# Start-up warm-up matmuls on the tensor engine, now paced by the progress of the first tile's gathers

A Trainium2 kernel in raw Bass, reviewed for correctness before it was run.

## The reference

~~~python
import numpy as np
import jax
import jax.numpy as jnp
def _softmax(x, axis=-1):
    return jax.nn.softmax(x, axis=axis)
def _gelu(x):
    return jax.nn.gelu(x, approximate=True)
def _silu(x):
    return jax.nn.silu(x)
def _sigmoid(x):
    return jax.nn.sigmoid(x)
def _layernorm(x, axis=-1, eps=1e-05):
    m = jnp.mean(x, axis=axis, keepdims=True)
    v = jnp.var(x, axis=axis, keepdims=True)
    return (x - m) / jnp.sqrt(v + eps)
def _scatter_add(tgt, idx, src, axis=0):
    return tgt.at[idx].add(src)
def _segment_sum(src, seg, n):
    return jax.ops.segment_sum(src, seg, n)
kernel_name = 'mk_dlrm_tower_d1_rec_r8_5aebca'
def setup_inputs(seed: int=0):
    np.random.seed(seed)
    _w = jnp.asarray
    def _rec_inputs():
        import jax
        import jax.numpy as jnp
        _tk = jax.random.key(seed)
        dense_ctx = jax.random.normal(jax.random.fold_in(_tk, 190), (2048, 16), jnp.float32)
        ids = jnp.stack([jax.random.randint(jax.random.fold_in(_tk, 200 + f), (2048,), 0, v, jnp.int32) for f, v in enumerate([1250, 1250, 125000, 125000, 12500, 125000, 125000, 125000, 1250, 12500, 12500, 12500, 12500, 12500, 1000, 1000, 125000, 12500, 1000, 1000, 1250, 12500, 1250, 12500, 12500, 1250, 125000, 125000, 1250, 1250, 12500, 12500, 12500, 125000, 125000, 1250, 125000, 1250, 1250])], axis=1)
        tbl_0 = 0.05 * jax.random.normal(jax.random.fold_in(_tk, 500 + 0), (1250, 16), jnp.float32)
        tbl_1 = 0.05 * jax.random.normal(jax.random.fold_in(_tk, 500 + 1), (1250, 16), jnp.float32)
        tbl_2 = 0.05 * jax.random.normal(jax.random.fold_in(_tk, 500 + 2), (125000, 16), jnp.float32)
        tbl_3 = 0.05 * jax.random.normal(jax.random.fold_in(_tk, 500 + 3), (125000, 16), jnp.float32)
        tbl_4 = 0.05 * jax.random.normal(jax.random.fold_in(_tk, 500 + 4), (12500, 16), jnp.float32)
        tbl_5 = 0.05 * jax.random.normal(jax.random.fold_in(_tk, 500 + 5), (125000, 16), jnp.float32)
        tbl_6 = 0.05 * jax.random.normal(jax.random.fold_in(_tk, 500 + 6), (125000, 16), jnp.float32)
        tbl_7 = 0.05 * jax.random.normal(jax.random.fold_in(_tk, 500 + 7), (125000, 16), jnp.float32)
        tbl_8 = 0.05 * jax.random.normal(jax.random.fold_in(_tk, 500 + 8), (1250, 16), jnp.float32)
        tbl_9 = 0.05 * jax.random.normal(jax.random.fold_in(_tk, 500 + 9), (12500, 16), jnp.float32)
        tbl_10 = 0.05 * jax.random.normal(jax.random.fold_in(_tk, 500 + 10), (12500, 16), jnp.float32)
        tbl_11 = 0.05 * jax.random.normal(jax.random.fold_in(_tk, 500 + 11), (12500, 16), jnp.float32)
        tbl_12 = 0.05 * jax.random.normal(jax.random.fold_in(_tk, 500 + 12), (12500, 16), jnp.float32)
        tbl_13 = 0.05 * jax.random.normal(jax.random.fold_in(_tk, 500 + 13), (12500, 16), jnp.float32)
        tbl_14 = 0.05 * jax.random.normal(jax.random.fold_in(_tk, 500 + 14), (1000, 16), jnp.float32)
        tbl_15 = 0.05 * jax.random.normal(jax.random.fold_in(_tk, 500 + 15), (1000, 16), jnp.float32)
        tbl_16 = 0.05 * jax.random.normal(jax.random.fold_in(_tk, 500 + 16), (125000, 16), jnp.float32)
        tbl_17 = 0.05 * jax.random.normal(jax.random.fold_in(_tk, 500 + 17), (12500, 16), jnp.float32)
        tbl_18 = 0.05 * jax.random.normal(jax.random.fold_in(_tk, 500 + 18), (1000, 16), jnp.float32)
        tbl_19 = 0.05 * jax.random.normal(jax.random.fold_in(_tk, 500 + 19), (1000, 16), jnp.float32)
        tbl_20 = 0.05 * jax.random.normal(jax.random.fold_in(_tk, 500 + 20), (1250, 16), jnp.float32)
        tbl_21 = 0.05 * jax.random.normal(jax.random.fold_in(_tk, 500 + 21), (12500, 16), jnp.float32)
        tbl_22 = 0.05 * jax.random.normal(jax.random.fold_in(_tk, 500 + 22), (1250, 16), jnp.float32)
        tbl_23 = 0.05 * jax.random.normal(jax.random.fold_in(_tk, 500 + 23), (12500, 16), jnp.float32)
        tbl_24 = 0.05 * jax.random.normal(jax.random.fold_in(_tk, 500 + 24), (12500, 16), jnp.float32)
        tbl_25 = 0.05 * jax.random.normal(jax.random.fold_in(_tk, 500 + 25), (1250, 16), jnp.float32)
        tbl_26 = 0.05 * jax.random.normal(jax.random.fold_in(_tk, 500 + 26), (125000, 16), jnp.float32)
        tbl_27 = 0.05 * jax.random.normal(jax.random.fold_in(_tk, 500 + 27), (125000, 16), jnp.float32)
        tbl_28 = 0.05 * jax.random.normal(jax.random.fold_in(_tk, 500 + 28), (1250, 16), jnp.float32)
        tbl_29 = 0.05 * jax.random.normal(jax.random.fold_in(_tk, 500 + 29), (1250, 16), jnp.float32)
        tbl_30 = 0.05 * jax.random.normal(jax.random.fold_in(_tk, 500 + 30), (12500, 16), jnp.float32)
        tbl_31 = 0.05 * jax.random.normal(jax.random.fold_in(_tk, 500 + 31), (12500, 16), jnp.float32)
        tbl_32 = 0.05 * jax.random.normal(jax.random.fold_in(_tk, 500 + 32), (12500, 16), jnp.float32)
        tbl_33 = 0.05 * jax.random.normal(jax.random.fold_in(_tk, 500 + 33), (125000, 16), jnp.float32)
        tbl_34 = 0.05 * jax.random.normal(jax.random.fold_in(_tk, 500 + 34), (125000, 16), jnp.float32)
        tbl_35 = 0.05 * jax.random.normal(jax.random.fold_in(_tk, 500 + 35), (1250, 16), jnp.float32)
        tbl_36 = 0.05 * jax.random.normal(jax.random.fold_in(_tk, 500 + 36), (125000, 16), jnp.float32)
        tbl_37 = 0.05 * jax.random.normal(jax.random.fold_in(_tk, 500 + 37), (1250, 16), jnp.float32)
        tbl_38 = 0.05 * jax.random.normal(jax.random.fold_in(_tk, 500 + 38), (1250, 16), jnp.float32)
        _rk = jax.random.fold_in(_tk, 7)
        W_top1 = 0.0606339 * jax.random.normal(jax.random.fold_in(_tk, 801), (272, 512), jnp.float32)
        W_top2 = 0.0441942 * jax.random.normal(jax.random.fold_in(_tk, 802), (512, 256), jnp.float32)
        W_top3 = 0.0625 * jax.random.normal(jax.random.fold_in(_tk, 803), (256, 1), jnp.float32)
        b_top1 = jnp.zeros((512,), jnp.float32)
        b_top2 = jnp.zeros((256,), jnp.float32)
        return (dense_ctx, ids, tbl_0, tbl_1, tbl_2, tbl_3, tbl_4, tbl_5, tbl_6, tbl_7, tbl_8, tbl_9, tbl_10, tbl_11, tbl_12, tbl_13, tbl_14, tbl_15, tbl_16, tbl_17, tbl_18, tbl_19, tbl_20, tbl_21, tbl_22, tbl_23, tbl_24, tbl_25, tbl_26, tbl_27, tbl_28, tbl_29, tbl_30, tbl_31, tbl_32, tbl_33, tbl_34, tbl_35, tbl_36, tbl_37, tbl_38, W_top1, b_top1, W_top2, b_top2, W_top3)
    dense_ctx, ids, tbl_0, tbl_1, tbl_2, tbl_3, tbl_4, tbl_5, tbl_6, tbl_7, tbl_8, tbl_9, tbl_10, tbl_11, tbl_12, tbl_13, tbl_14, tbl_15, tbl_16, tbl_17, tbl_18, tbl_19, tbl_20, tbl_21, tbl_22, tbl_23, tbl_24, tbl_25, tbl_26, tbl_27, tbl_28, tbl_29, tbl_30, tbl_31, tbl_32, tbl_33, tbl_34, tbl_35, tbl_36, tbl_37, tbl_38, W_top1, b_top1, W_top2, b_top2, W_top3 = _rec_inputs()
    def _L0_rec_setup():
        import jax, jax.numpy as jnp
        import numpy as np
        B, F0, D = (256, 39, 16)
        LAYER_SIZES = [128, 128, 128]
        key = jax.random.key(seed)
        ks = jax.random.split(key, 1 + 2 * len(LAYER_SIZES))
        inputs = jax.random.normal(ks[0], (B, F0, D), dtype=jnp.float32)
        out = {'inputs': inputs}
        field_nums = [F0]
        for i, size in enumerate(LAYER_SIZES):
            fk = field_nums[-1]
            fan_in = F0 * fk
            scale = np.sqrt(2.0 / (fan_in + size)).astype(np.float32)
            out[f'w{i}'] = jax.random.normal(ks[1 + 2 * i], (F0, fk, size), dtype=jnp.float32) * scale
            out[f'b{i}'] = jnp.zeros((size,), dtype=jnp.float32)
            field_nums.append(size // 2)
        return out
    _L0_rec_all = _L0_rec_setup()
    _L0_rec_in = {k: v for k, v in _L0_rec_all.items() if k in ('w0', 'w1', 'w2', 'b0', 'b1', 'b2')}
    del _L0_rec_all
    return {'dense_ctx': dense_ctx, 'ids': ids, 'tbl_0': tbl_0, 'tbl_1': tbl_1, 'tbl_2': tbl_2, 'tbl_3': tbl_3, 'tbl_4': tbl_4, 'tbl_5': tbl_5, 'tbl_6': tbl_6, 'tbl_7': tbl_7, 'tbl_8': tbl_8, 'tbl_9': tbl_9, 'tbl_10': tbl_10, 'tbl_11': tbl_11, 'tbl_12': tbl_12, 'tbl_13': tbl_13, 'tbl_14': tbl_14, 'tbl_15': tbl_15, 'tbl_16': tbl_16, 'tbl_17': tbl_17, 'tbl_18': tbl_18, 'tbl_19': tbl_19, 'tbl_20': tbl_20, 'tbl_21': tbl_21, 'tbl_22': tbl_22, 'tbl_23': tbl_23, 'tbl_24': tbl_24, 'tbl_25': tbl_25, 'tbl_26': tbl_26, 'tbl_27': tbl_27, 'tbl_28': tbl_28, 'tbl_29': tbl_29, 'tbl_30': tbl_30, 'tbl_31': tbl_31, 'tbl_32': tbl_32, 'tbl_33': tbl_33, 'tbl_34': tbl_34, 'tbl_35': tbl_35, 'tbl_36': tbl_36, 'tbl_37': tbl_37, 'tbl_38': tbl_38, 'W_top1': W_top1, 'b_top1': b_top1, 'W_top2': W_top2, 'b_top2': b_top2, 'W_top3': W_top3, 'L0_rec_w0': _L0_rec_in['w0'], 'L0_rec_w1': _L0_rec_in['w1'], 'L0_rec_w2': _L0_rec_in['w2'], 'L0_rec_b0': _L0_rec_in['b0'], 'L0_rec_b1': _L0_rec_in['b1'], 'L0_rec_b2': _L0_rec_in['b2']}
def reference(dense_ctx, ids, tbl_0, tbl_1, tbl_2, tbl_3, tbl_4, tbl_5, tbl_6, tbl_7, tbl_8, tbl_9, tbl_10, tbl_11, tbl_12, tbl_13, tbl_14, tbl_15, tbl_16, tbl_17, tbl_18, tbl_19, tbl_20, tbl_21, tbl_22, tbl_23, tbl_24, tbl_25, tbl_26, tbl_27, tbl_28, tbl_29, tbl_30, tbl_31, tbl_32, tbl_33, tbl_34, tbl_35, tbl_36, tbl_37, tbl_38, W_top1, b_top1, W_top2, b_top2, W_top3, L0_rec_w0, L0_rec_w1, L0_rec_w2, L0_rec_b0, L0_rec_b1, L0_rec_b2):
    import jax
    import jax.numpy as jnp
    def _L0_rec_ref(inputs, w0, w1, w2, b0, b1, b2):
        import jax, jax.numpy as jnp
        import numpy as np
        B, F0, D = (256, 39, 16)
        LAYER_SIZES = [128, 128, 128]
        x0 = inputs
        xk = inputs
        params = [(w0, b0), (w1, b1), (w2, b2)]
        n_layers = len(params)
        direct = []
        for idx, (W, b) in enumerate(params):
            z = jnp.einsum('bhd,bkd,hks->bsd', x0, xk, W) + b[None, :, None]
            z = jax.nn.relu(z)
            if idx != n_layers - 1:
                half = z.shape[1] // 2
                xk = z[:, :half, :]
                direct.append(z[:, half:, :])
            else:
                direct.append(z)
        logit = jnp.sum(jnp.concatenate(direct, axis=1), axis=-1)
        return logit
    e = jnp.stack([tbl_0[ids[:, 0]], tbl_1[ids[:, 1]], tbl_2[ids[:, 2]], tbl_3[ids[:, 3]], tbl_4[ids[:, 4]], tbl_5[ids[:, 5]], tbl_6[ids[:, 6]], tbl_7[ids[:, 7]], tbl_8[ids[:, 8]], tbl_9[ids[:, 9]], tbl_10[ids[:, 10]], tbl_11[ids[:, 11]], tbl_12[ids[:, 12]], tbl_13[ids[:, 13]], tbl_14[ids[:, 14]], tbl_15[ids[:, 15]], tbl_16[ids[:, 16]], tbl_17[ids[:, 17]], tbl_18[ids[:, 18]], tbl_19[ids[:, 19]], tbl_20[ids[:, 20]], tbl_21[ids[:, 21]], tbl_22[ids[:, 22]], tbl_23[ids[:, 23]], tbl_24[ids[:, 24]], tbl_25[ids[:, 25]], tbl_26[ids[:, 26]], tbl_27[ids[:, 27]], tbl_28[ids[:, 28]], tbl_29[ids[:, 29]], tbl_30[ids[:, 30]], tbl_31[ids[:, 31]], tbl_32[ids[:, 32]], tbl_33[ids[:, 33]], tbl_34[ids[:, 34]], tbl_35[ids[:, 35]], tbl_36[ids[:, 36]], tbl_37[ids[:, 37]], tbl_38[ids[:, 38]]], axis=1)
    z = _L0_rec_ref(e, L0_rec_w0, L0_rec_w1, L0_rec_w2, L0_rec_b0, L0_rec_b1, L0_rec_b2)
    z = z.reshape(z.shape[0], -1)
    h = jnp.concatenate([z, dense_ctx], axis=1)
    h = jnp.maximum(h @ W_top1 + b_top1, 0.0)
    h = jnp.maximum(h @ W_top2 + b_top2, 0.0)
    y = h @ W_top3
    return y
_drawn_inputs = setup_inputs
def setup_inputs(seed=0):
    import zlib
    import numpy as np
    out = dict(_drawn_inputs(seed))
    spreads = {'b_top1': (0.0, 2.0),
     'b_top2': (0.0, 2.0),
     'L0_rec_b0': (0.0, 0.346),
     'L0_rec_b1': (0.0, 0.527),
     'L0_rec_b2': (0.0, 0.8)}
    factors = {'tbl_0': 8.0,
     'tbl_1': 8.0,
     'tbl_2': 8.0,
     'tbl_3': 8.0,
     'tbl_4': 8.0,
     'tbl_5': 8.0,
     'tbl_6': 8.0,
     'tbl_7': 8.0,
     'tbl_8': 8.0,
     'tbl_9': 8.0,
     'tbl_10': 8.0,
     'tbl_11': 8.0,
     'tbl_12': 8.0,
     'tbl_13': 8.0,
     'tbl_14': 8.0,
     'tbl_15': 8.0,
     'tbl_16': 8.0,
     'tbl_17': 8.0,
     'tbl_18': 8.0,
     'tbl_19': 8.0,
     'tbl_20': 8.0,
     'tbl_21': 8.0,
     'tbl_22': 8.0,
     'tbl_23': 8.0,
     'tbl_24': 8.0,
     'tbl_25': 8.0,
     'tbl_26': 8.0,
     'tbl_27': 8.0,
     'tbl_28': 8.0,
     'tbl_29': 8.0,
     'tbl_30': 8.0,
     'tbl_31': 8.0,
     'tbl_32': 8.0,
     'tbl_33': 8.0,
     'tbl_34': 8.0,
     'tbl_35': 8.0,
     'tbl_36': 8.0,
     'tbl_37': 8.0,
     'tbl_38': 8.0,
     'L0_rec_w0': 8.0,
     'L0_rec_w1': 6.219,
     'L0_rec_w2': 4.701,
     'dense_ctx': 8.0}
    for name, (base, spread) in spreads.items():
        noise = np.random.default_rng([zlib.crc32(name.encode()), seed]).standard_normal(out[name].shape)
        drawn = base * np.exp(spread * noise) if base else spread * noise
        out[name] = jnp.asarray(drawn.astype(out[name].dtype))
    for name, factor in factors.items():
        out[name] = (out[name] * factor).astype(out[name].dtype)
    return out
~~~

## The kernel before

This version passed the check below.

Parts that the change does not touch are left out, as marked.

~~~python
import concourse.bass as bass
from concourse import mybir
from contextlib import ExitStack
F32 = mybir.dt.float32
F32R = mybir.dt.float32r
I32 = mybir.dt.int32
ALU = mybir.AluOpType
ACT = mybir.ActivationFunctionType
BATCH, NF, D, S, K1 = 2048, 39, 16, 128, 64
DENSE, H1, H2 = 16, 512, 256
GAP = 32
DX = 3 * GAP
TB = 128
TILES = BATCH // TB
DC = 4
CPT = D // DC
N = DC * TB
R2 = 2 * NF
FORMS = NF * (NF + 1) // 2
R0 = 128
FULL0 = FORMS // R0
T0 = FULL0 + 1
REST = FORMS - FULL0 * R0
PARTS = 3
REST0 = (PARTS - 1) * GAP + REST
LOWS = slice(0, REST)
ROWS = slice(2 * GAP, 2 * GAP + NF)
assert 0 < REST <= GAP
T1 = 20
PAIRS = T1 // 2
PRE = 4
WARM = 37
L1B, L2, STEPS = PAIRS - PRE, PAIRS, 2 * PAIRS
KIND = "GVPVGPVGVPVGVGVGVGVP"
SPL = [k for k in range(STEPS) if KIND[k] != "P"]
PLAIN = [k for k in range(STEPS) if KIND[k] == "P"]
NS = len(SPL)
PRING, HRING = 4, 4
XSLOTS = PAIRS + PRE
TRANSPOSE_AT, X2_AT = 0, 3
SUM_AT = [3, 5, 7, 9, 11, 13, 15]
SQUARE_AT = [6, 7, 10, 12, 14, 16, 18]
CONTRACT_AT = [6, 8, 10, 12, 14, 16, 19]
REST_AT = 17
DIRECT0_AT, UPPER0_AT, LOWER0_AT, RELU2_AT, DIRECT1_AT, RELU1_AT = 2, 3, 4, 5, 8, 8
HIGH_AT, FULL_AT, LOW_AT = 15, 17, 18
FOLD0A_AT, FOLD0_AT, FOLD1A_AT, FOLD1_AT = 14, (12, 14, 16, 18), 8, (6, 8, 10, 12)
FOLDS = 5
COL1 = (0, 1, 0, 2)
AUX = 1 + T0
SCRATCH = 4
SINGLE = 2 * PRE + 3
TURN = [(i + PRE) % PAIRS for i in range(PAIRS)]
SINGLE_STEPS = [k for k in range(STEPS) if TURN[k % PAIRS] == SINGLE // 2]
assert all(k in SPL for k in SINGLE_STEPS)
CHUNKS = TILES * CPT
D0, D1 = slice(0, DC), slice(DC, D)
NEXT_IDS_AT = (2, 0)
GATHERS = [[1, 2, 3, 5, 9, 14, 16, 18, 19], [1, 2, 3, 5, 6, 8, 9, 10],
           [1, 2, 3, 5, 6, 9, 10, 12, 14, 16, 18, 19], [1, 2, 3, 5, 6, 8, 9, 10, 18, 19]]
ORDER = [(-1, k) for k in range(L1B, L2)] + [(i, k) for i in range(CHUNKS) for k in range(STEPS)
                                             if not (i == CHUNKS - 1 and L1B <= k < L2)]
def counts(kinds):
    table, n = {}, 0
    for i in range(-1, CHUNKS):
        for k in range(STEPS):
            n += KIND[k] in kinds and (i, k) in STEPSET
            table[i, k] = n
    return table
STEPSET = set(ORDER)
STEP, SPLITS, ONPOOL, ONDVE, PLAINS, STORED = (counts(kinds) for kinds in ("GVP", "GV", "G", "V", "P", "GP"))
STORED_STEPS = [o for o in ORDER if KIND[o[1]] != "V"]
SPLIT_STEPS = [o for o in ORDER if KIND[o[1]] != "P"]
def upto(T, ref, table, c, k):
    i = CPT * ref + c
    per = table[2 * CPT - 1, STEPS - 1] - table[CPT - 1, STEPS - 1]
    return T * per + table[i, k] - ref * per
def p_slot(ref, c, k):
    return (STORED[CPT * ref + c, k] - 1) % PRING
def h_slot(ref, c, k):
    return (SPLITS[CPT * ref + c, k] - 1) % HRING
def p_user(ref, c, k):
    n = STORED[CPT * ref + c, k] - 1 - PRING
    return None if n < 0 else (STORED_STEPS[n][0] - CPT * ref, STORED_STEPS[n][1])
def h_user(ref, c, k):
    n = SPLITS[CPT * ref + c, k] - 1 - HRING
    return None if n < 0 else (SPLIT_STEPS[n][0] - CPT * ref, SPLIT_STEPS[n][1])
READS = AUX - 1
PER = dict(aux=AUX * CPT, reads=READS * CPT)
def x_slot(chunk, p):
    return PRE * (chunk % 2) + p if p < PRE else PRE + p
def field(t, j):
    return NF - 1 if t == SINGLE else 2 * t + j - (2 if t > SINGLE else 0)
def fills(T, c, p):
    return 2 * T + c // 2 + 1 if p < PRE else CPT * T + c + 1
def build(nc, ids, tables, x0_dram, sel0_d, inc_d, w0a_d, w0b_d, w1_d, w2_d, b_d, dense_d, wt1_d, wx_d, bt1_d, wt2_d, bt2_d,
          wt3_d, out):
    ctx = ExitStack()
    with ctx:
        def sb(name, shape, dt=F32):
            return ctx.enter_context(nc.sbuf_tensor(name, shape, dt))
        def pb(name, shape):
            return ctx.enter_context(nc.psum_tensor(name, shape, F32))
        def sem(name):
            return ctx.enter_context(nc.semaphore(name))
        ids_sb = sb("ids_sb", [TB, TILES, NF], I32)
        idx = sb("idx", [TB, NF], I32)
        emb = sb("emb", [TB, NF, D])
        emb_h = sb("emb_h", [TB, NF, D], F32R)
        emb2 = sb("emb2", [TB, D, 2, NF])
        x2 = sb("x2", [R2, N], F32R)
        sel0 = sb("sel0", [128, 2 * N], F32R)
        rows = sb("rows", [ROWS.stop, N])
        sq = sb("sq", [R0, 2, N])
        sqx = sb("sqx", [REST0, N], F32R)
        xb = sb("xb", [128, XSLOTS, 2, N])
        P = sb("P", [128, PRING, 2, N])
        Ph = sb("Ph", [128, HRING, 2, N], F32R)
        Pl = sb("Pl", [128, HRING, 2, N], F32R)
        w0 = sb("w0", [R0, FULL0, S])
        w0x = sb("w0x", [REST0, S], F32R)
        wp = sb("wp", [128, len(PLAIN), 2, S])
        wh = sb("wh", [128, NS, 2, S], F32R)
        wl = sb("wl", [128, NS, 2, S], F32R)
        bias = sb("bias", [S, 3])
        dense0 = sb("dense0", [DX, 2 * N], F32R)
        dir0 = sb("dir0", [128, CPT, N])
        dir1 = sb("dir1", [128, CPT - 1, N])
        feat = sb("feat", [128, 2, BATCH])
        ident = sb("ident", [128, 128])
        wt3 = sb("wt3", [128, H2 // 128])
        bt1 = sb("bt1", [128, H1 // 128])
        bt2 = sb("bt2", [128, H2 // 128])
        rows_sb, rest_sq = rows[ROWS, :], rows[LOWS, :]
        xflat = xb[:, :, :, :].rearrange("p q j n -> p (q j n)")
        at = [0]
        def stage(rows, a, b):
            at[0] += a * b
            return xflat[0:rows, at[0] - a * b:at[0]].rearrange("p (a b) -> p a b", b=b)
        sel = sel0[0:R2, 0:T0 * R0].rearrange("p (t r) -> p t r", r=R0)
        sel0_st, inc = stage(R2, T0, R0), stage(R0, T0, NF)
        w0a_st, w0b_st = stage(R0, T0, S), stage(R0, T0, S)
        assert at[0] + NS * 2 * S <= XSLOTS * 2 * N
        at[0] = XSLOTS * 2 * N - NS * 2 * S
        assert at[0] >= 2 * PRE * 2 * N
        w_st = stage(128, NS, 2 * S).rearrange("p q (j m) -> p q j m", j=2)
        xt = xb[:, :, :, :].rearrange("p q j n -> p (q j) n")
        wt1 = xt[:, 0:2, :]
        wt2 = xt[:, 2:4, :].rearrange("p a (b n) -> p (a b) n", n=H2)
        wx_st = xt[0:DX, 4, :]
        dense_st = xt[0:DX, 16:20, :].rearrange("p t n -> p (t n)")
        y_sb = xt[0:1, 12:16, :].rearrange("p t n -> p (t n)")
        h1 = xt[:, 20:28, :].rearrange("p (u m) n -> p u m n", u=2)
        h2 = xt[:, 8:12, :].rearrange("p (u m) n -> p u m n", u=2)
        W1_SLOTS = (0, 4, 5, 6)
        assert SPL[0] == 0 and all(L1B <= SPL[q] < L2 for q in W1_SLOTS[1:])
        W1_PARTS = ((slice(0, 1), slice(0, 256)), (slice(4, 7), slice(256, 1024)))
        wt1_flat = wt1.rearrange("p t n -> p (t n)")
        wx = emb_h[0:DX, :, :].rearrange("p f d -> p (f d)")[:, 0:H1]
        def wt1_part(w, t, m):
            q, j = divmod(t * (H1 // 128) + m, 2)
            return w[:, W1_SLOTS[q], j, :]
        def wt1_cols(w, slots):
            return w[:, slots].rearrange("p q j m -> p (q j m)")
        ps = pb("ps", [128, 8, N])
        z1_ps = ps[:, 0:2, :]
        z2_ps = ps[:, 2, :]
        z0_ps = ps[:, 3:5, :]
        aux_ps = ps[:, 5, :]
        p_ps = ps[:, 6:8, :]
        early_ps = [(ps[:, 6, :], ps[:, 7, :], aux_ps, ps[:, 7, :], aux_ps, ps[:, 7, :], aux_ps),
                    (ps[:, 2, :], ps[:, 1, :], aux_ps, ps[:, 1, :], aux_ps, ps[:, 1, :], aux_ps)]
        m1_ps, m2_ps, m3_ps = ps[:, 4:8, :], ps[:, 0:2, :], ps[:, 3, :]
        ids_in = sem("ids_in")
        weights_in = sem("weights_in")
        parts_made = sem("parts_made")
        weights_made = sem("weights_made")
        incident = sem("incident")
        idx_ready = sem("idx_ready")
        gathered = sem("gathered")
        emb_high = sem("emb_high")
        emb_low = sem("emb_low")
        emb_full = sem("emb_full")
        first_high = sem("first_high")
        first_full = sem("first_full")
        first_low = sem("first_low")
        first_x = sem("first_x")
        settled = sem("settled")
        aux_ready = sem("aux_ready")
        aux_read = sem("aux_read")
        rows_ready = sem("rows_ready")
        rows_written = sem("rows_written")
        rows_settled = sem("rows_settled")
        xb_in = [sem(f"xb_in_{q}") for q in range(XSLOTS)]
        products = sem("products")
        rounded = sem("rounded")
        low_dve = sem("low_dve")
        low_pool = sem("low_pool")
        plain_done = sem("plain_done")
        split_done = sem("split_done")
        rest_high = sem("rest_high")
        rest_square = sem("rest_square")
        rest_ready = sem("rest_ready")
        squares_done = sem("squares_done")
        xk1_ready = sem("xk1_ready")
        xk2_ready = sem("xk2_ready")
        xk1_upper = sem("xk1_upper")
        xk2_upper = sem("xk2_upper")
        z0_read = sem("z0_read")
        z1_read = sem("z1_read")
        z2_read = sem("z2_read")
        folds0 = sem("folds0")
        folds1 = sem("folds1")
        dense_in = sem("dense_in")
        mlp_in = sem("mlp_in")
        mlp_high = sem("mlp_high")
        mlp_low = sem("mlp_low")
        dense_high = sem("dense_high")
        dense_low = sem("dense_low")
        feat_high = sem("feat_high")
        feat_low = sem("feat_low")
        m1_ready = sem("m1_ready")
        m1_read = sem("m1_read")
        m2_ready = sem("m2_ready")
        m2_read = sem("m2_read")
        m3_ready = sem("m3_ready")
        m3_read = sem("m3_read")
        out_done = sem("out_done")
        block = ctx.enter_context(nc.Block())
        def dram_pair(k):
            p = TURN[k % PAIRS]
            return (w1_d if k < L2 else w2_d)[:, 2 * p:2 * p + 2, :]
        n_loads = 8 + STEPS
        all_steps, all_splits = len(ORDER), len(SPLIT_STEPS)
        chunks = TILES * CPT
        blocks = BATCH // N
        lo, hi = slice(0, K1), slice(K1, S)
        FREED = (0, 1, 2, 3)
        def feat_slot(s):
            return (all_splits + FREED[s]) % HRING
        def ring_left(s):
            return all_splits - HRING + 1 + FREED[s]
        dense = (dense0[:, :], sel0[0:DX, :])
        def feat_block(s):
            return feat[:, :, s * N:(s + 1) * N]
        @block.sync
        def _(sp):
            sp.dma_start(ids_sb[:, :, :], ids.rearrange("(t p) f -> p t f", p=TB)).then_inc(ids_in, 16)
            for dst, src in ((w0a_st, w0a_d), (w0b_st, w0b_d), (inc, inc_d), (sel0_st, sel0_d),
                             (bias[:, :], b_d), (wt3[:, :], wt3_d), (bt1[:, :], bt1_d), (bt2[:, :], bt2_d)):
                sp.dma_start(dst, src).then_inc(weights_in, 16)
            for q, k in enumerate(SPL):
                sp.dma_start(w_st[:, q], dram_pair(k)).then_inc(weights_in, 16)
            for q, k in enumerate(PLAIN):
                sp.dma_start(wp[:, q], dram_pair(k)).then_inc(weights_in, 16)
            def write_rows(T, c):
                sp.wait_ge(rows_ready, T * CPT + c + 1)
                sp.dma_start(x0_dram[c % SCRATCH, 0:NF, :], rows_sb).then_inc(rows_written, 16)
                sp.wait_ge(rows_written, 16 * (T * CPT + c + 1))
                sp.sem_inc(rows_settled, 1)
            def spread(c, p):
                q = x_slot(c, p)
# ... lines 263 to 274 left out
                sp.wait_ge(products, p - PRE + 1)
                spread(0, p)
            for p in range(PRE):
                sp.wait_ge(products, PAIRS - PRE + p + 1)
                spread(1, p)
            def tile(T, ref, last=False):
                for c in range(CPT):
                    if not (last and c >= 2):
                        write_rows(T, c + 2)
                    if last and c == CPT - 1:
                        continue
                    for i, p in enumerate(TURN):
                        if last and c == 2 and p < PRE:
                            continue
                        sp.wait_ge(products, upto(T, ref, STEP, c, L2 + i))
                        spread(c + 2 if p < PRE else c + 1, p)
            with sp.Fori(0, TILES - 1) as T:
                tile(T, 1)
            tile(TILES - 1, TILES - 1, last=True)
            sp.wait_ge(products, STEP[CHUNKS - 2, STEPS - 1])
            sp.dma_start(wt1, wt1_d[0:256, :].rearrange("(t p) n -> p t n", p=128)).then_inc(mlp_in, 16)
            sp.dma_start(wt2, wt2_d.rearrange("(t p) n -> p t n", p=128)).then_inc(mlp_in, 16)
            sp.dma_start(wx_st, wx_d).then_inc(mlp_in, 16)
            sp.wait_ge(products, STEP[CHUNKS - 1, L2 + 1])
            sp.dma_start(dense_st, dense_d).then_inc(dense_in, 16)
            sp.wait_ge(m3_read, BATCH // N)
            sp.dma_start(out.rearrange("(a n) o -> a (n o)", a=1), y_sb).then_inc(out_done, 16)
            sp.wait_ge(out_done, 16)
        @block.gpsimd
        def _(pool):
            pool.memset(ident[:, :], 0.0).then_inc(idx_ready, 1)
            pool.wait_ge(idx_ready, 1)
            pool.affine_select(out=ident[:, :], in_=ident[:, :], compare_op=ALU.not_equal, fill=1.0, base=0,
                               pattern=[[-1, 128]], channel_multiplier=1).then_inc(idx_ready, 1)
            pool.wait_ge(ids_in, 16)
            def take_ids(T):
                pool.sem_inc(settled, 1)
                pool.tensor_copy(idx[:, :], ids_sb[:, bass.ds(T, 1), :].rearrange("p a f -> p (a f)"))\
                    .then_inc(idx_ready, 1)
                pool.wait_ge(idx_ready, T + 3)
                pool.sem_inc(settled, 1)
            def gather(f):
                pool.indirect_dma_start(emb[:, f, :], None, tables[f],
                                        bass.IndirectOffsetOnAxis(ap=idx[:, f:f + 1], axis=0))\
                    .then_inc(gathered, 16)
            def low(T, ref, c, k):
                pool.wait_ge(rounded, upto(T, ref, SPLITS, c, k))
                pool.tensor_tensor(Pl[:, h_slot(ref, c, k)], P[:, p_slot(ref, c, k)], Ph[:, h_slot(ref, c, k)],
                                   ALU.subtract).then_inc(low_pool, 1)
            def rest_low(T, chunk):
                pool.wait_ge(rest_high, T * CPT + chunk + 1)
                pool.wait_ge(rest_square, T * CPT + chunk + 1)
                pool.tensor_tensor(sqx[LOWS, :], rest_sq, sqx[LOWS, :], ALU.subtract).then_inc(rest_ready, 1)
            def low_emb(T):
                pool.wait_ge(emb_high, T + 1)
                pool.tensor_tensor(emb2[:, :, 1, :], emb[:, :, :].rearrange("p f d -> p d f"),
                                   emb_h[:, :, :].rearrange("p f d -> p d f"),
                                   ALU.subtract).then_inc(emb_low, 1)
            def fold(buf, col, done, T, stage, last, half):
                if stage:
                    pool.wait_ge(done, FOLDS * T + stage)
                if stage == 0:
                    o_, x, y = buf[:, 1], buf[:, 0], buf[:, 1]
                elif stage == 1:
                    o_, x, y = buf[:, last], buf[:, half], buf[:, last]
                elif stage == 2:
                    o_, x, y = buf[:, last], buf[:, 1], buf[:, last]
                elif stage == 3:
                    o_, x, y = buf[:, last, N // 2:], buf[:, last, :N // 2], buf[:, last, N // 2:]
                else:
                    o_ = feat[:, col, bass.ds(T * TB, TB)]
                    x, y = buf[:, last, N // 2:N // 2 + TB], buf[:, last, N // 2 + TB:]
                pool.tensor_tensor(o_, x, y, ALU.add).then_inc(done, 1)
            def fold0(T, stage):
                fold(dir0, 0, folds0, T, stage, 3, 2)
            def fold1(T, stage):
                fold(dir1, 1, folds1, T, stage, 2, 0)
            take_ids(0)
            for f in range(NF):
                gather(f)
            def next_ids(T):
                pool.wait_ge(emb_full, T)
                pool.wait_ge(emb_low, T)
                take_ids(T)
            next_ids(1)
            early, early2 = 11, 18
            for f in range(early):
                gather(f)
            for k in range(L1B, L2):
                if KIND[k] == "G":
                    low(0, 0, -1, k)
            for f in range(early, early2):
                gather(f)
            def tile(T, ref, fields, first=False, last=False):
                todo = [list(f) for f in fields]
                for c in range(CPT):
                    for k in range(STEPS):
                        if KIND[k] == "G" and (CPT * ref + c, k) in STEPSET:
                            low(T, ref, c, k)
                        if k == REST_AT and not (last and c >= 2):
                            rest_low(T, c + 2)
                        if (c, k) == NEXT_IDS_AT and todo[2]:
                            next_ids(T + 2)
                        part = min(c, 1) if (c, k) < NEXT_IDS_AT else 2
                        n = GATHERS[c].count(k) + (first and c == 0 and k in FOLD1_AT)
                        for f in todo[part][:n]:
                            gather(f)
                        todo[part] = todo[part][n:]
                        if c == 0 and not first and k in FOLD1_AT:
                            if k == FOLD1_AT[0]:
                                pool.wait_ge(z2_read, T * CPT)
                            fold1(T - 1, FOLD1_AT.index(k) + 1)
                        if c == 2 and k == FOLD1A_AT:
                            pool.wait_ge(z2_read, T * CPT + 2)
                            fold1(T, 0)
                        if c == 1 and k == FOLD0A_AT:
                            pool.wait_ge(z0_read, T * CPT + 2)
                            pool.wait_ge(z1_read, T * CPT + 2)
                            fold0(T, 0)
                        if c == CPT - 1 and k in FOLD0_AT:
                            if k == FOLD0_AT[0]:
                                pool.wait_ge(z0_read, T * CPT + CPT)
                                pool.wait_ge(z1_read, T * CPT + CPT)
                            fold0(T, FOLD0_AT.index(k) + 1)
                        if c == 1 and k == LOW_AT and not last:
                            low_emb(T + 1)
            late, soon = len(GATHERS[0]), len(GATHERS[1])
            cut = NF - late - soon
            assert sum(map(len, GATHERS)) == NF
            start, middle, rest = range(0, cut), range(cut, cut + late), range(cut + late, NF)
            assert cut + late - early2 == len(GATHERS[0]) + len(FOLD1_AT)
            tile(0, 0, (range(early2, cut + late), rest, start), first=True)
            with pool.Fori(1, TILES - 2) as T:
                tile(T, 1, (middle, rest, start))
            tile(TILES - 2, TILES - 2, (middle, rest, ()))
            tile(TILES - 1, TILES - 1, ((), (), ()), last=True)
            pool.wait_ge(z2_read, chunks)
            for stage in range(1, FOLDS):
                fold1(TILES - 1, stage)
        @block.scalar
        def _(act):
            act.wait_ge(weights_in, 16 * n_loads)
            act.activation(sel, sel0_st, ACT.Copy).then_inc(parts_made, 1)
            act.activation(wh[:, :, :, :], w_st, ACT.Copy).then_inc(parts_made, 1)
            act.wait_ge(weights_made, 3)
            act.activation(w0x[:, :], w0b_st[0:REST0, FULL0], ACT.Copy).then_inc(parts_made, 1)
            def high_emb(T):
                act.wait_ge(gathered, (T + 1) * (16 * NF))
                act.activation(emb_h[:, :, :], emb[:, :, :], ACT.Copy).then_inc(emb_high, 1)
            def full_emb(T):
                act.activation(emb2[:, :, 0, :], emb[:, :, :].rearrange("p f d -> p d f"), ACT.Copy)\
                    .then_inc(emb_full, 1)
            def copy_x(T, number):
                act.wait_ge(aux_ready, T * PER["aux"] + number + 1)
                act.activation(rows_sb, aux_ps[0:NF], ACT.Copy).then_inc(rows_ready, 1)
                act.activation(x2[:, :], aux_ps[0:R2], ACT.Copy).then_inc(aux_read, 1)
            def square(T, number, t, bank=aux_ps):
                act.wait_ge(aux_ready, T * PER["aux"] + number + 1)
                act.activation(sq[:, t % 2, :], bank, ACT.Square).then_inc(aux_read, 1)
            def rest_squares(T, chunk, number, bank=aux_ps):
                act.wait_ge(aux_ready, T * PER["aux"] + number + 1)
# ... lines 436 to 454 left out
            def part(x, d):
                return x[:, :, d].rearrange("p f d -> p d f")
            act.wait_ge(gathered, 16 * NF)
            act.activation(emb_h[:, :, D0], emb[:, :, D0], ACT.Copy).then_inc(first_high, 1)
            act.activation(emb2[:, D0, 0, :], part(emb, D0), ACT.Copy).then_inc(first_full, 1)
            act.activation(emb_h[:, :, D1], emb[:, :, D1], ACT.Copy).then_inc(emb_high, 1)
            act.wait_ge(aux_ready, 1)
            act.activation(x2[:, :], aux_ps[0:R2], ACT.Copy).then_inc(first_x, 1)
            act.activation(rows_sb, aux_ps[0:NF], ACT.Copy).then_inc(rows_ready, 1)
            act.wait_ge(rows_ready, 1)
            act.sem_inc(aux_read, 1)
            square(0, 2, 0, early_ps[0][1])
            rest_squares(0, 0, 1, early_ps[0][0])
# ... lines 468 to 588 left out
        def _(dve):
# ... lines 590 to 597 left out
            dve.wait_ge(incident, 1)
            dve.scalar_tensor_tensor(out=w0[0:NF, 0, :], in0=aux_ps[0:NF, 0:S], scalar=-0.5, in1=w0a_st[0:NF, 0, :],
                                     op0=ALU.mult, op1=ALU.add).then_inc(weights_made, 1)
            def product(T, ref, c, k):
# ... lines 602 to 690 left out
            with dve.Fori(1, TILES - 1) as T:
                tile(T, 1)
            tile(TILES - 1, TILES - 1, last=True)
            def low_feat(s):
                dve.wait_ge(split_done, ring_left(s))
                dve.wait_ge(feat_high, s + 1)
                dve.tensor_tensor(Pl[:, feat_slot(s)], feat_block(s), Ph[:, feat_slot(s)], ALU.subtract).then_inc(feat_low, 1)
            def low_dense(i):
                r = slice(GAP, 2 * GAP)
                dve.wait_ge(dense_high, i + 1)
                dve.tensor_tensor(dense[i][r], dense_st[r, i * 2 * N:(i + 1) * 2 * N], dense[i][r], ALU.subtract)\
                    .then_inc(dense_low, 1)
            low_dense(0)
            low_feat(0)
            low_dense(1)
            for s in range(1, blocks):
                low_feat(s)
        @block.tensor
        def _(pe):
            def transposes(quarter):
                for d in range(DC):
                    m = pe.transpose(aux_ps[0:R2, d * TB:(d + 1) * TB],
                                     emb2[:, quarter * DC + d, :, :].rearrange("p a f -> p (a f)"), ident[:, :])
                m.then_inc(aux_ready, 1)
            def sums(t, bank=aux_ps):
                r = R0 if t < FULL0 else REST0
                pe.matmul(bank[0:r], sel[:, t, 0:r], x2[:, :], start=True, stop=True)\
                    .then_inc(aux_ready, 1)
            def contract0(t, bank, start, stop):
                if t < FULL0:
                    m = pe.matmul(z0_ps[:, bank], w0[:, t, :], sq[:, t % 2, :], start=start, stop=stop)
                else:
                    m = pe.matmul(z0_ps[:, bank], w0x[:, :], sqx[:, :], start=start, stop=stop)
                if stop:
                    m.then_inc(squares_done, 1)
            def z_of(c, k):
                return z1_ps[:, c % 2] if k < L1B else z1_ps[:, (c + 1) % 2] if k < L2 else z2_ps
            def plain(T, ref, c, k, stop):
                pe.wait_ge(products, upto(T, ref, STEP, c, k))
                for j in range(2):
                    m = pe.matmul(z_of(c, k), wp[:, PLAIN.index(k), j, :], P[:, p_slot(ref, c, k), j, :],
                                  start=k in (L1B, L2) and j == 0, stop=stop and j == 1)
                m.then_inc(plain_done, 1)
            def high(T, ref, c, k):
                q, twice = SPL.index(k), k in SINGLE_STEPS
                pe.wait_ge(rounded, upto(T, ref, SPLITS, c, k))
                for j in range(2):
                    for i, w in enumerate((wh,) if twice and j else (wh, wl)):
                        pe.matmul(z_of(c, k), w[:, q, j, :], Ph[:, h_slot(ref, c, k), j, :],
                                  start=k in (L1B, L2) and i + j == 0, stop=False)
            def low(T, ref, c, k, stop):
                q = SPL.index(k)
                if KIND[k] == "G":
                    pe.wait_ge(low_pool, upto(T, ref, ONPOOL, c, k))
                else:
                    pe.wait_ge(low_dve, upto(T, ref, ONDVE, c, k))
                for j in range(2):
                    m = pe.matmul(z_of(c, k), wh[:, q, j, :], Pl[:, h_slot(ref, c, k), j, :], start=False,
                                  stop=stop and j == 1)
                m.then_inc(split_done, 1)
            def contract(T, ref, c, k, late):
                group_end = k in (L1B - 1, STEPS - 1)
                if KIND[k] == "P":
                    plain(T, ref, c, k, group_end and not late)
                else:
                    high(T, ref, c, k)
                if late:
                    low(T, ref, *late, group_end and KIND[k] == "P")
                if KIND[k] == "P":
                    return None
                if group_end:
                    low(T, ref, c, k, True)
                    return None
                return c, k
            pe.wait_ge(weights_in, 16 * n_loads)
            pe.wait_ge(weights_made, 1)
            for t in range(T0):
                rows = slice(0, R0 if t < FULL0 else REST)
                m = pe.matmul(aux_ps[0:NF, 0:S], inc[rows, t, :], w0a_st[rows, t, :], start=t == 0, stop=t == T0 - 1)
            m.then_inc(incident, 1)
            for i in range(WARM):
                pe.matmul(z1_ps[:, 0], wp[:, 0, 0, :], wp[:, 0:2].rearrange("p q j m -> p (q j m)"), start=True, stop=True)
            pe.wait_ge(weights_made, 5)
            pe.wait_ge(parts_made, 1)
            pe.wait_ge(idx_ready, 2)
            pe.wait_ge(first_full, 1)
            pe.wait_ge(first_low, 1)
            late = None
            for g in range(2):
                if g:
                    pe.wait_ge(weights_made, 8)
                    pe.wait_ge(emb_full, 1)
                    pe.wait_ge(emb_low, 1)
                transposes(g)
                if g:
                    pe.wait_ge(aux_read, READS + 1)
                else:
                    pe.wait_ge(first_x, 1)
                for i, t in enumerate((FULL0, 0, 1)):
                    if i == 2 and not g:
                        pe.wait_ge(aux_read, 1)
                    sums(t, early_ps[g][i])
                for t in range(FULL0):
                    if g and t < PRE:
                        late = contract(0, 0, -1, L1B + t, late)
                    pe.wait_ge(aux_read, READS * g + 2 + t)
                    contract0(t, g, t == 0, False)
                    if t + 2 < FULL0:
                        sums(t + 2, early_ps[g][t + 3])
                pe.wait_ge(rest_ready, g + 1)
                contract0(FULL0, g, False, True)
            assert not late
            def tile(T, ref, first=False, last=False):
                late = None
                for c in range(CPT):
                    no0 = last and c >= 2
                    for k in range(STEPS):
                        number = AUX * (c + 2)
                        aux = T * PER["reads"] + READS * (c + 2)
                        if k == TRANSPOSE_AT and not no0:
                            pe.wait_ge(emb_full, T + 1 + (c + 2) // CPT)
                            pe.wait_ge(emb_low, T + 1 + (c + 2) // CPT)
                            pe.wait_ge(aux_read, aux)
                            pe.wait_ge(rest_square, T * CPT + c + 2)
                            transposes((c + 2) % CPT)
                        if k in CONTRACT_AT and not no0:
                            t, opens = CONTRACT_AT.index(k), k == min(CONTRACT_AT)
                            if opens:
                                pe.wait_ge(products, upto(T, ref, STEP, c, L1B - 1))
                            if t < FULL0:
                                pe.wait_ge(aux_read, aux + 2 + t)
                            else:
                                pe.wait_ge(rest_ready, T * CPT + c + 3)
                            contract0(t, c % 2, opens, t == T0 - 1)
                        if k in SUM_AT and not no0:
                            t = SUM_AT.index(k)
                            pe.wait_ge(aux_read, aux + 1 + t)
                            sums(t)
                        if (CPT * ref + c, k) not in STEPSET:
                            continue
                        if k == L2:
                            pe.wait_ge(z2_read, T * CPT + c)
                        late = contract(T, ref, c, k, late)
                assert not late
            tile(0, 0, first=True)
            with pe.Fori(1, TILES - 1) as T:
                tile(T, 1)
            tile(TILES - 1, TILES - 1, last=True)
            pe.wait_ge(mlp_low, 3)
            for s in range(blocks + 2):
                if s < blocks:
                    pe.wait_ge(dense_low, s // 2 + 1)
                    pe.wait_ge(feat_low, s + 1)
                    for m in range(H1 // 128):
                        if s:
                            pe.wait_ge(m1_read, 4 * (s - 1) + m + 1)
                        o_, ms = m1_ps[:, m, :], slice(m * 128, (m + 1) * 128)
                        pe.matmul(o_, wx[:, ms], dense[s // 2][:, s % 2 * N:(s % 2 + 1) * N], start=True, stop=False)
                        for t in range(2):
                            for w, x in ((wh, Ph), (wl, Ph), (wh, Pl)):
                                i = pe.matmul(o_, wt1_part(w, t, m), x[:, feat_slot(s), t, :], start=False, stop=t == 1 and x is Pl)
# ... lines 852 to 869 left out
def kernel(**inputs):
# ... lines 871 to 873 left out
    a = {k: np.ascontiguousarray(v) for k, v in inputs.items()}
    sel0 = np.zeros((2, NF, T0, R0), np.float32)
    inc = np.zeros((R0, T0, NF), np.float32)
    w = a["L0_rec_w0"]
    w0a = np.zeros((R0, T0, S), w.dtype)
    w0b = np.zeros((R0, T0, S), w.dtype)
    for e in range(FORMS):
        offset, i = divmod(e, NF)
        j = (i + offset) % NF
        t, r0 = divmod(e, R0)
        for r in ([r0] if t < FULL0 else [r0 + GAP * part for part in range(PARTS)]):
# ... lines 885 to 909 left out
    names = list(arrays)
    for f in range(NF):
        arrays[f"tbl_{f}"] = a[f"tbl_{f}"]
    nc = bacc.Bacc("TRN2", target_bir_lowering=False, num_devices=1)
    ap = {k: nc.dram_tensor(f"{k}_in", v.shape, mybir.dt.from_np(v.dtype), kind="ExternalInput").ap()
          for k, v in arrays.items()}
    out = nc.dram_tensor("y_out", (BATCH, 1), F32, kind="ExternalOutput").ap()
    x0_dram = nc.dram_tensor("x0_dram", (SCRATCH, NF, N), F32, kind="Internal").ap()
    build(nc, ap["ids"], [ap[f"tbl_{f}"] for f in range(NF)], x0_dram, *[ap[k] for k in names[1:]], out)
    return run_bass_kernel_spmd(nc, [{f"{k}_in": v for k, v in arrays.items()}], core_ids=[0]).results[0]["y_out"]
~~~

## The change

While the Pool queue issues the 39 embedding gathers of the first tile, the tensor engine has only dummy matmuls to run, and its clock falls back if it goes idle before the real work begins. Instead of 37 dummy matmuls in one burst, the kernel now spreads 36 over the gather phase. Pool raises a new semaphore `issued` after every third gather, and the tensor engine waits for the next value before each group of three. The array should then still be warm when the first transposes can start.

~~~diff
--- before.py
+++ after.py
@@ -28,9 +28,9 @@
 assert 0 < REST <= GAP
 T1 = 20
 PAIRS = T1 // 2
 PRE = 4
-WARM = 37
+PACE = 3
 L1B, L2, STEPS = PAIRS - PRE, PAIRS, 2 * PAIRS
 KIND = "GVPVGPVGVPVGVGVGVGVP"
 SPL = [k for k in range(STEPS) if KIND[k] != "P"]
 PLAIN = [k for k in range(STEPS) if KIND[k] == "P"]
@@ -177,8 +177,9 @@
         weights_made = sem("weights_made")
         incident = sem("incident")
         idx_ready = sem("idx_ready")
         gathered = sem("gathered")
+        issued = sem("issued")
         emb_high = sem("emb_high")
         emb_low = sem("emb_low")
         emb_full = sem("emb_full")
         first_high = sem("first_high")
@@ -351,8 +352,10 @@
                 fold(dir1, 1, folds1, T, stage, 2, 0)
             take_ids(0)
             for f in range(NF):
                 gather(f)
+                if f % PACE == PACE - 1:
+                    pool.sem_inc(issued, 1)
             def next_ids(T):
                 pool.wait_ge(emb_full, T)
                 pool.wait_ge(emb_low, T)
                 take_ids(T)
@@ -767,9 +770,11 @@
             for t in range(T0):
                 rows = slice(0, R0 if t < FULL0 else REST)
                 m = pe.matmul(aux_ps[0:NF, 0:S], inc[rows, t, :], w0a_st[rows, t, :], start=t == 0, stop=t == T0 - 1)
             m.then_inc(incident, 1)
-            for i in range(WARM):
+            for i in range(PACE, NF):
+                if i % PACE == 0:
+                    pe.wait_ge(issued, i // PACE)
                 pe.matmul(z1_ps[:, 0], wp[:, 0, 0, :], wp[:, 0:2].rearrange("p q j m -> p (q j m)"), start=True, stop=True)
             pe.wait_ge(weights_made, 5)
             pe.wait_ge(parts_made, 1)
             pe.wait_ge(idx_ready, 2)
~~~

## The check

The check is the build for the chip, then a run in the instruction-level simulator with its race detector on. The run must end, and the outputs must be finite and agree with the reference within bounds. The ways it can end:

A. it passes
B. a data race: two accesses to the same memory (SBUF, PSUM or DRAM) that nothing orders, a PSUM bank conflict among them
C. a semaphore race: a wait that different increments can meet, or an increment or clear that is not ordered with a wait and can change what the wait sees
D. deadlock or hang: instructions wait on each other for ever, whether the build finds the cycle, the simulator stops, or the run times out
E. NaN or inf turns up in an output or on the way
F. wrong values: finite, but they differ from the reference by more than the check allows
G. a read of memory that was never written or still holds another tile's data, or an access out of bounds
H. the build refuses the kernel: no space, an operand or instruction that the hardware rules do not allow, or a check of the builder such as low-precision accumulation
I. the chip stops the program with an error

## The review, before the run

**Counts on `issued`.** Pool increments when `f % PACE == PACE - 1`, so at f = 2, 5, …, 38, which is 13 increments. The tensor engine runs `for i in range(PACE, NF)`, i = 3…38, and waits at i = 3, 6, …, 36 for values 1…12. Every wait can be met and the thirteenth increment is spare. Both loops are unrolled Python outside any `Fori`, so nothing repeats per tile. The later gather loops (`early`, `early2`, `tile`) do not touch the semaphore.

**Semaphore race.** `issued` has one writer, the Pool sequencer, through `pool.sem_inc(issued, 1)` in program order. It has one reader and is never cleared here. The waits are `>=` on a rising count, so increments that run ahead do no harm. A sequencer increment does not mean that the preceding gather has landed, but no data rests on this one. The dummy matmuls read `wp`, and real use of `emb` still goes through `gathered`, as in `act.wait_ge(gathered, 16 * NF)`. Gather completions go to `gathered` in sixteens, so the two kinds of increment are not mixed.

**Deadlock.** The new edge runs from Pool to the tensor engine. Before the gathers, Pool waits only on its own `idx_ready` (memset 1, `affine_select` 2, `take_ids(0)` copy 3, against `T + 3` = 3) and on `ids_in` from the first sync DMA. Neither depends on the tensor engine. The first Pool waits that could, `next_ids(1)` on `emb_full` and `emb_low`, come after all 13 increments. The matmuls that raise `incident` precede the paced loop, so the vector engine's chain to `weights_made` is not held up by it. No cycle.

**PSUM.** The dummies write `z1_ps[:, 0]`, bank 0. The setup product uses `aux_ps`, bank 5. The early squares phase uses banks 6, 7 and 5, then 2, 1 and 5, with `z0_ps` in 3 and 4. In the code shown, the first real user of bank 0 is `contract(0, 0, -1, L1B + t, late)`, later on the same in-order engine, and it opens with `start=True`. Nobody reads the dummy results. Spreading them in time meets no other engine in that bank, because a reader must wait for a real group to finish.

**SBUF.** `wp` is complete before the loop: `pe.wait_ge(weights_in, 16 * n_loads)` with `n_loads` = 28, and the sync queue issues 8 + 14 + 6 = 28 loads. `wp` is not staged in `xb` and has no later writer in the code shown. In the code shown, reuse of the `xb` staging by `spread` still hangs on `products`.

**Ordering lost.** None. The removed burst raised no semaphore, so no consumer counted on the number 37. The change only adds order, and a delayed tensor engine is safe because its consumers wait on semaphores.

**Shapes and build.** The matmul call is unchanged: 128 columns of stationary operand, 512 of moving, one bank of fp32. `sem_inc` is already used on Pool, sync and scalar queues. Semaphores total 69 with the new one (14 of them `xb_in`), against the 256 that the Trainium skill's overview page gives per core, of which some are reserved. `WARM` has no other use in the code shown.

**Numerics.** No value that reaches the output changes.

**Least trusted place.** The `pool.sem_inc` directly behind an indirect DMA. The visible earlier uses follow a wait or stand before a copy. If the increment were folded into the DMA's completion, its order would be lost; nothing in the code suggests that.

A 94%, B 1%, C 2%, D 1%, E 0.3%, F 0.5%, G 0.2%, H 0.8%, I 0.2%

Forecast: A.

## The result

The version passed the check. It also gave the right result on a Trainium2 chip.

## An earlier try

An earlier version of this change failed with a semaphore race:

~~~text
SemaphoreRace: PE (I-4105) waits for semaphore $106 gathered >= 16, which can be met by Pool (I-481) (incremented it to 16) and also by Pool (I-553) (incremented it to 400): on hardware the wait may pass after either.
~~~

From that version to this one:

~~~diff
--- before.py
+++ after.py
@@ -23,18 +23,19 @@
 REST = FORMS - FULL0 * R0
 PARTS = 3
 REST0 = (PARTS - 1) * GAP + REST
 LOWS = slice(0, REST)
 ROWS = slice(2 * GAP, 2 * GAP + NF)
 assert 0 < REST <= GAP
 T1 = 20
 PAIRS = T1 // 2
 PRE = 4
+PACE = 3
 L1B, L2, STEPS = PAIRS - PRE, PAIRS, 2 * PAIRS
 KIND = "GVPVGPVGVPVGVGVGVGVP"
 SPL = [k for k in range(STEPS) if KIND[k] != "P"]
 PLAIN = [k for k in range(STEPS) if KIND[k] == "P"]
 NS = len(SPL)
 PRING, HRING = 4, 4
 XSLOTS = PAIRS + PRE
 TRANSPOSE_AT, X2_AT = 0, 3
 SUM_AT = [3, 5, 7, 9, 11, 13, 15]
@@ -171,18 +172,19 @@
                     (ps[:, 2, :], ps[:, 1, :], aux_ps, ps[:, 1, :], aux_ps, ps[:, 1, :], aux_ps)]
         m1_ps, m2_ps, m3_ps = ps[:, 4:8, :], ps[:, 0:2, :], ps[:, 3, :]
         ids_in = sem("ids_in")
         weights_in = sem("weights_in")
         parts_made = sem("parts_made")
         weights_made = sem("weights_made")
         incident = sem("incident")
         idx_ready = sem("idx_ready")
         gathered = sem("gathered")
+        issued = sem("issued")
         emb_high = sem("emb_high")
         emb_low = sem("emb_low")
         emb_full = sem("emb_full")
         first_high = sem("first_high")
         first_full = sem("first_full")
         first_low = sem("first_low")
         first_x = sem("first_x")
         settled = sem("settled")
         aux_ready = sem("aux_ready")
@@ -345,18 +347,20 @@
                     x, y = buf[:, last, N // 2:N // 2 + TB], buf[:, last, N // 2 + TB:]
                 pool.tensor_tensor(o_, x, y, ALU.add).then_inc(done, 1)
             def fold0(T, stage):
                 fold(dir0, 0, folds0, T, stage, 3, 2)
             def fold1(T, stage):
                 fold(dir1, 1, folds1, T, stage, 2, 0)
             take_ids(0)
             for f in range(NF):
                 gather(f)
+                if f % PACE == PACE - 1:
+                    pool.sem_inc(issued, 1)
             def next_ids(T):
                 pool.wait_ge(emb_full, T)
                 pool.wait_ge(emb_low, T)
                 take_ids(T)
             next_ids(1)
             early, early2 = 11, 18
             for f in range(early):
                 gather(f)
             for k in range(L1B, L2):
@@ -761,20 +765,21 @@
                     low(T, ref, c, k, True)
                     return None
                 return c, k
             pe.wait_ge(weights_in, 16 * n_loads)
             pe.wait_ge(weights_made, 1)
             for t in range(T0):
                 rows = slice(0, R0 if t < FULL0 else REST)
                 m = pe.matmul(aux_ps[0:NF, 0:S], inc[rows, t, :], w0a_st[rows, t, :], start=t == 0, stop=t == T0 - 1)
             m.then_inc(incident, 1)
-            for f in range(NF - 1):
-                pe.wait_ge(gathered, 16 * (f + 1))
+            for i in range(PACE, NF):
+                if i % PACE == 0:
+                    pe.wait_ge(issued, i // PACE)
                 pe.matmul(z1_ps[:, 0], wp[:, 0, 0, :], wp[:, 0:2].rearrange("p q j m -> p (q j m)"), start=True, stop=True)
             pe.wait_ge(weights_made, 5)
             pe.wait_ge(parts_made, 1)
             pe.wait_ge(idx_ready, 2)
             pe.wait_ge(first_full, 1)
             pe.wait_ge(first_low, 1)
             late = None
             for g in range(2):
                 if g:
~~~

## Which parts matter

Each of these was run through the same check:

- the change without its part at lines 355 to 355 (from `def next_ids(T):`) of the kernel before: deadlocked ("DeadlockException: Deadlock detected! / simulate(): machine quiescent with 43 timeline(s) still parked — deadlock: /   core 0 I-1468: parked on SemWait { wait: SyncWait { sync_type: semaphore, id: 116, ant_name: Some("aux_ready"), wait_mode: sem_ge_imm, wait_value: Some(1), wait_reg: None }, receive_overhead_ns: 8 }")

## Why

**The increment decides whether the kernel ends at all.** Pool raises `issued` by `if f % PACE == PACE - 1:` at f = 2, 5, …, 38, which is 13 times. The tensor engine waits at i = 3, 6, …, 36 by `pe.wait_ge(issued, i // PACE)`, for 1 to 12, so every wait has its increment and one is spare.

The run without the Pool part shows how hard the gate is. In the tensor engine's code, the first `issued` wait stands before `transposes(0)`, whose last instruction raises `aux_ready`. With no increment the tensor engine stops at that first wait and `aux_ready` stays at 0. Code that needs `aux_ready` then parks. The printed waiter, `aux_ready` with wait value 1, fits `act.wait_ge(aux_ready, 1)`. The message prints only that one of the 43 parked timelines, so the stop of the tensor engine itself follows from the code and not from the text.

**One increment, one meaning.** The earlier try paced the same dummy matmuls by `pe.wait_ge(gathered, 16 * (f + 1))`. It was refused: the wait for 16 could be met by one Pool instruction that brought the count to 16 and also by another that brought it to 400. 400 is 25 × 16.

The gathers are in flight together and share `gathered`, so nothing fixes whose completion fills a partial count. The Trainium skill, "DMA: Bandwidth & Descriptors", says the same of two DMAs that share a semaphore: a wait on part of the sum can pass on the other DMA's increments.

`issued` avoids this because its only writer is `pool.sem_inc(issued, 1)`, in the order of Pool's own queue. Value n can come from the n-th increment alone.

**The waits on `gathered` that remain in the code shown are of another kind.** `act.wait_ge(gathered, 16 * NF)` needs all 39 first-tile gathers, so no subset can meet it. The second tile's gathers come behind `next_ids(1)`, which waits for `emb_full` and `emb_low`. They cannot add to the count early.

**No data rests on `issued`.** The dummies read `wp`, complete after `pe.wait_ge(weights_in, 16 * n_loads)`, and write `z1_ps[:, 0]`. In the code shown the next writer of that bank is `contract(0, 0, -1, L1B + t, late)`, later on the same engine, and it opens with `start=True`. An `issued` count that runs ahead of the landed gathers therefore harms nothing. The same count used to guard a read of `emb` would be too weak (not run).

**No cycle.** Before its 13 increments Pool waits only for `ids_in` and its own `idx_ready`. Had the pacing reached into the second tile's gathers, Pool would first have to pass `next_ids(1)`. The scalar engine's shown code raises no `emb_full` before `act.wait_ge(aux_ready, 1)`, which needs the transposes behind the pacing. Whether that version would close a cycle is not settled (not run; part of the scalar and vector code is left out).

**The numbers fit with little to spare.** NF = 39 is a multiple of PACE. A wait for 14 would never be met (not run).

**Not settled.** No run shows whether the array stays warm, or whether the kernel became faster. `issued` marks Pool's passing a gather in its queue, not the gather's data, so how evenly the dummies spread is not shown either.

## On a chip

The simulator pass found no race in this run and values within the check's bounds, but it does not show whether the paced dummies fall close enough together to keep the tensor engine's clock up; no timing was shown. The chip run reported here gave the right result, and the Trainium skill's "TensorE: Matmul & The Clock Gate" describes the clock falling back after idle windows of about 3.4 µs.

## The review in hindsight

The forecast was right. The step that decided it was "A sequencer increment does not mean that the preceding gather has landed, but no data rests on this one", together with the remark that gather completions go to `gathered`, "so the two kinds of increment are not mixed". The earlier try failed exactly where pacing used partial counts of `gathered`.

The count of 13 increments against waits for 1 to 12 also held. The run with the increment left out deadlocked, which fits those waits being real gates.

The place named as least trusted, an increment directly behind an indirect DMA, did no harm in the runs reported. One slip in the review: it splits the loads as 8 + 14 + 6, but `KIND` has 16 split steps and 4 plain ones, so the split is 8 + 16 + 4. The total of 28, on which the argument rests, is the same.

## What to carry to other kernels

When one engine is to follow the progress of many DMAs in flight, do not wait on partial sums of the semaphore they share: different completions can meet such a wait. If data is needed, wait for the full total, and check that no later DMA can add to that semaphore before it is reached. If only pacing is needed, let the issuing queue raise a separate semaphore in program order, and make sure that no access to what the DMA reads or writes rests on it. Then check that the issuing queue needs nothing from the paced engine before those increments, and count increments against the largest wait, because even a wait before dummy work can stop the whole kernel.
